# A change to a kernel

A Trainium2 kernel in raw Bass. Each change is traced through the code before it is run; then its result is given, and at the end why.

## The inputs

The reference program's inputs, by name, type and shape:

~~~text
x: float32 [8, 512, 512]
condB_theta: float32 [8]
condB_phi: float32 [8]
condB_t: float32 [8]
condB_safetyscore: float32 [8]
condB_gatescore: float32 [8]
L1_cond_W1: float32 [128, 512]
L1_cond_b1: float32 [512]
L1_cond_W2: float32 [512, 512]
L1_cond_b2: float32 [512]
L1_cond_Wsc: float32 [512, 512]
L1_cond_bsc: float32 [512]
L1_cond_Wsh: float32 [512, 512]
L1_cond_bsh: float32 [512]
L1_cond_gamma: float32 [512, 512]
L1_cond_beta: float32 [512, 512]
L1_cond_W_in: float32 [512, 512]
L1_cond_b_in: float32 [512]
L1_cond_W_out: float32 [512, 512]
L1_cond_b_out: float32 [512]
L2_cond_U: float32 [512, 32]
L2_cond_V: float32 [512, 32]
L2_cond_safety_bias: float32 [512]
L2_cond_gate_w1: float32 [128, 512]
L2_cond_gate_b1: float32 [128]
L2_cond_gate_w2: float32 [1, 128]
L2_cond_gate_b2: float32 [1]
L2_cond_resp_w: float32 [512, 32]
L2_cond_resp_b: float32 [512]
L3_cond_Wq: float32 [512, 512]
L3_cond_bq: float32 [512]
L3_cond_Wk: float32 [512, 512]
L3_cond_bk: float32 [512]
L3_cond_Wv: float32 [512, 512]
L3_cond_bv: float32 [512]
L3_cond_Wo: float32 [512, 512]
L3_cond_bo: float32 [512]
L3_cond_W1: float32 [512, 2048]
L3_cond_b1: float32 [2048]
L3_cond_W2: float32 [2048, 512]
L3_cond_b2: float32 [512]
L3_cond_gamma1: float32 [512]
L3_cond_beta1: float32 [512]
L3_cond_gamma2: float32 [512]
L3_cond_beta2: float32 [512]
~~~

## The kernel

This version passes the check below. Parts that the changes do not touch are left out, as marked.

~~~python
import itertools
import math
from contextlib import ExitStack
import numpy as np
import concourse.bass as bass
import concourse.mybir as mybir
from concourse.alu_op_type import AluOpType as ALU
F32 = mybir.dt.float32
F32R = mybir.dt.float32r
ACT = mybir.ActivationFunctionType
P = 128
B, S, D = 8, 512, 512
J = D // P
# ... lines 14 to 76 left out
def modulation_engines(nc, ctx, io, keep, psum):
# ... lines 78 to 222 left out
    def vector(dve, ahead):
# ... lines 224 to 287 left out
        def finish(b, jo):
            dve.wait_ge(product, J * AT[1, b] + jo + 1)
            xs = x[b % XSLOTS][:, jo, :]
            dve.scalar_tensor_tensor(xs, bank(J * AT[1, b] + jo), small(smalls, "b_out", jo), xs, ALU.add, ALU.add,
                                     accum_out=keep["pooled"][:, b, jo:jo + 1]).then_inc(result, 1)
# ... lines 293 to 295 left out
        def weight_low(k, raw, part=0, parts=1):
            at = slice(part * J * D // parts, (part + 1) * J * D // parts)
# ... lines 298 to 362 left out
        for k in range(B + 1):
# ... lines 364 to 373 left out
            if 0 < k < B - 1:
                finish(k - 1, 0)
# ... lines 376 to 383 left out
            if k >= B - 1:
                finish(k - 1, 0)
# ... lines 386 to 404 left out
            if k:
                finish(k - 1, 1)
# ... lines 407 to 409 left out
            if k:
                finish(k - 1, 2)
            if k == B - 1:
                finish(k - 1, 3)
# ... lines 414 to 434 left out
            if k and k != B - 1:
                finish(k - 1, 3)
# ... lines 437 to 1494 left out
                if at in (2, 6):
                    if at == 2:
                        modulation["freed"](pe, 42)
                    p_piece(0, (at - 2) // 2)
                    p_piece(0, (at - 2) // 2 + 1)
            if n == 14:
                if at in (1, 2):
                    if at == 1:
                        pe.wait_ge(steer_dve, 7)
                        pe.wait_ge(row_made, 6)
                    steer_piece(0, 2 * (at - 1))
                    steer_piece(0, 2 * (at - 1) + 1)
                if at == 7:
                    tokens_in(0, 0)
                    tokens_in(0, 1)
            if n == 15:
                if at == 1:
                    tokens_in(0, 2)
                    tokens_in(0, 3)
                if at in (5, 6):
                    tokens_back(0, 2 * (at - 5))
                    tokens_back(0, 2 * (at - 5) + 1)
        def slots(after):
            for n in SLOTS:
                for u in range(STEPS):
                    if 0 <= n < GROUPS:
                        score(n, u)
                    if turn_at(n, u):
                        turn(*turn_at(n, u))
                    if 0 <= n - 1 < GROUPS:
                        if u == 4:
                            context(n - 1, 0)
                        if u == 5:
                            context(n - 1, 1)
                            context(n - 1, 3)
                        if u == 6:
                            context(n - 1, 2)
                    beside(n, u)
                    after(n, u)
        return ahead, slots
    def wait_units(eng, n):
        eng.wait_ge(s_full, UNITS * (n + 1))
    def wait_exponentials(eng):
        eng.wait_ge(e_act, exps_until(GROUPS - 1, UNITS - 1))
    def wait_turns(eng):
        eng.wait_ge(t_full, len(TURNS) * GROUPS)
    def wait_turns_taken(eng):
        counts = TURN_TAKEN[-1][1]
        eng.wait_ge(t_act, counts["act"])
        eng.wait_ge(t_dve, counts["dve"])
    def wait_contexts(eng):
        eng.wait_ge(v_done, T * GROUPS)
    def wait_contexts_out(eng):
        eng.wait_ge(ctx_out, GROUPS)
    def wait_results(eng):
        wait_full(eng, ("wo", B - 1, J - 1))
    def wait_results_taken(eng):
        wait_taken(eng, ("wo", B - 1, J - 1))
    def wait_first(eng):
        eng.wait_ge(xl_set, J * (B + 1))
    def wait_projected(eng):
        wait_full(eng, ("k", B - 1, G - 1))
    def wait_split(eng):
        eng.wait_ge(xl_set, J * B)
    def wait_stacked(eng):
        wait_stack(eng, GROUPS - 1, range(HG))
    return {"sync": sync, "gpsimd": gpsimd, "vector": vector, "scalar": scalar, "tensor": tensor, "units": wait_units,
            "exponentials": wait_exponentials, "turns": wait_turns, "turns_taken": wait_turns_taken, "contexts": wait_contexts,
            "contexts_out": wait_contexts_out, "results": wait_results, "results_taken": wait_results_taken, "first": wait_first,
            "projected": wait_projected, "mask": mask, "split": wait_split, "stacked": wait_stacked, "st": st, "mv": mv, "var": var, "rstd": rstd}
HALF = M // 2
FACTORS = 7
A11, A12, A22, S4, S1, S2, S3 = range(FACTORS)
X11, T1, T2, T3, T4, X22, X21 = range(FACTORS)
PRODUCTS = {1: (A11, X11), 6: (S2, T2), 7: (S3, T3), 4: (A22, T4), 5: (S1, T1), 2: (A12, X21), 3: (S4, X22)}
PRODUCT_AT = {k: n for n, k in enumerate(PRODUCTS)}
PARTIALS = 5
SPLIT_ORDER = (X11, X22, X21, T1, T3, T2, T4)
SPLIT_AT = {i: n for n, i in enumerate(SPLIT_ORDER)}
RING = 3
START, MID, TOKENS, CENTRE = 4, 6, (7, 7, 8, 8), 10
# ... lines 1576 to 1583 stand in the diff
    return sum(k % RING == n % RING for k in LOADED if k <= n)
QUARTER = M // J
ACT_F, ACT_HI, ACT_LO, W2_AT, H1 = 0, TILE // 4, TILE // 4 * 3, TILE // 4 * 5, TILE // 4 * 5 + 6 * TILE
FIRST_STEPS = 4
def feed_forward_engines(nc, ctx, io, keep, psum, attention):
    smalls, ident, pb, late = keep["smalls"], keep["ident"], keep["pb"], keep["late"]
    st, mv, var, rstd = (attention[n] for n in ("st", "mv", "var", "rstd"))
    def sem(name):
        return ctx.enter_context(nc.semaphore("c_" + name))
    by_half = lambda a: a.rearrange("p n (j h) d -> p (n j) (h d)", h=2)
    w1_hi = [keep["stack"][n][:].rearrange("p (j h) t -> p j (h t)", h=2) for n in range(2)]
    w1_lo, w1_raw = ([by_half(keep[k][:, 2 * n:2 * n + 2, :, :]) for n in range(2)] for k in ("weights", "raw"))
    place = lambda name, n, dt: late(f"w2_{name}{n}", [P, QUARTER, D], dt, W2_AT + n * TILE)[:]
    w2_hi = [keep["w2_first"][:, 0, :, :]] + [place("hi", 2 * q - 1, F32R) for q in range(1, J)]
    w2_lo = [keep["w2_first"][:, 1, :, :]] + [place("lo", 2 * q - 2, F32R) for q in range(1, J)]
    w2_raw = [keep["samples"][:, 1, :, :]] + [place("raw", 2 * q - 2, F32) for q in range(1, J)]
    x, d, tok, base = keep["raw"][:, 4, :, :], keep["raw"][:, 5, :, :], keep["tokens"], keep["result"]
    h_hi, h_lo = (keep["normed"][:, J * part:J * (part + 1), :] for part in range(2))
    act_f = late("act", [P, S], F32, ACT_F)
    act_hi, act_lo = ([late(f"act_{n}{k}", [P, S], F32R, at + k * TILE // 4)[:] for k in range(2)]
                      for n, at in (("hi", ACT_HI), ("lo", ACT_LO)))
    rows_of = lambda a: a.rearrange("p n j d -> p (n j) d")
    ring = [keep["stack"][0][:], rows_of(keep["weights"][:, 0:2, :, :]), keep["stack"][1][:]]
    ring = [a.rearrange("p n d -> p (n d)")[:, 0:FACTORS * 4 * P].rearrange("p (a h k c) -> p a h k c", a=FACTORS, h=2, k=2) for a in ring]
    given = [attention["mask"][:], keep["early"][:]]
    given = [a.rearrange("p (k a c) -> p k a c", k=2, a=2) for a in given]
    whole_tile = keep["stack_f"][1][:, 7, :]
    partial = rows_of(keep["raw"][:, 2:4, :, :])[:, 6:8, :].rearrange("p n (h s) -> p (n h) s", h=2)
    u2, u3 = (partial[:, n, :] for n in (2, 3))
    beside_first = partial[:, 0:2, :]
    beside_0 = rows_of(keep["weights"][:, 2:4, :, :])
    beside_1 = late("h1", [P, 2 * FACTORS, S], F32R, H1)
    units = [lambda n: keep["normed"][:, n, :] if n < 2 * J else beside_0[:, n - 2 * J, :], lambda n: beside_1[:, n, :]]
    unit = lambda b, i, part: units[b % 2](2 * i + part)
    w1_ld, w2_ld = [sem(f"w1_ld{n}") for n in range(2)], [sem(f"w2_ld{n}") for n in range(J)]
    w1_hi_set, w1_lo_set, w2_hi_set, w2_lo_set = sem("w1_hi_set"), sem("w1_lo_set"), sem("w2_hi_set"), sem("w2_lo_set")
    x_ld, out_st = sem("x_ld"), sem("out_st")
    mid_set, base_set = sem("mid_set"), sem("base_set")
    tin_full, stat_set, mv_set, spread_full = sem("tin_full"), sem("stat_set"), sem("mv_set"), sem("spread_full")
    var_set, rstd_set, centred, normed = sem("var_set"), sem("rstd_set"), sem("centred"), sem("normed")
    h_set, sum_set, h_hi_set, h_lo_set = sem("h_set"), sem("sum_set"), sem("h_hi_set"), sem("h_lo_set")
    hidden_full, gelu_set, act_hi_set, act_lo_set = sem("hidden_full"), sem("gelu_set"), sem("act_hi_set"), sem("act_lo_set")
    added, summed, biased, gated = sem("added"), sem("summed"), sem("biased"), sem("gated")
    given_ld, factor_sum, factor_hi, factor_lo = sem("given_ld"), sem("factor_sum"), sem("factor_hi"), sem("factor_lo")
    factor_st, factor_ld = ([sem(f"factor_{n}{k}") for k in range(count)] for n, count in (("st", 2), ("ld", RING)))
    product_full, copied, partial_set, pair_gelu = sem("product_full"), sem("copied"), sem("partial_set"), sem("pair_gelu")
    hidden = lambda n: psum[:, 2 + n % 2, :]
    product_bank = lambda k: psum[:, 3 if k in (7, 2, 3) else 2, :].rearrange("p (h s) -> p h s", h=2)
    product_out = lambda k: product_bank(k)[:, int(k in (6, 5, 3)), :]
    total = lambda j: psum[:, (4, 5, 6, 1)[j], :]
    turn = lambda n: psum[:, 7 * (n % 2), :]
    chunk = lambda w, c: w[c // QUARTER][:, :, c % QUARTER * 2 * P:(c % QUARTER + 1) * 2 * P]
    w1_tile = lambda w, j, m: w[m // HALF][:, j, m % HALF * P:(m % HALF + 1) * P]
    w2_row = lambda w, m: w[m // QUARTER][:, m % QUARTER, :]
    block_of = {X11: (0, 0), T1: (0, 0), T3: (0, 1), X21: (1, 0), T4: (1, 0), X22: (1, 1), T2: (1, 1)}
    quadrant = lambda k, t: tok[:, 2 * k:2 * k + 2, S // 2 * t:S // 2 * (t + 1)]
    block = lambda i: quadrant(*block_of[i])
    by_block = lambda a: a.rearrange("p (j s) -> p j s", j=2)
    by_factor = lambda a: a.rearrange("p n d -> p (n d)").rearrange("p (a h k c) -> p a h k c", a=FACTORS, h=2, k=2)
    made_in = [ring[0], ring[1]] + [by_factor(beside_1[:, FACTORS * n:FACTORS * (n + 1), :]) for n in range(2)] + [
        by_factor(keep["normed"][:, 0:FACTORS, :])] * 2 + [ring[0], ring[1]]
    as_stored = lambda place: place.rearrange("p a h k c -> p (a h k c)").bitcast(F32)
    parts = (("a", 0, slice(0, 1), slice(A11, A11 + 1)), ("b", 1, slice(0, 2), slice(A12, A22 + 1)),
             ("d", 0, slice(0, 2), slice(S2, S3 + 1)), ("c", 1, slice(0, 2), slice(S4, S1 + 1)))
    made_of = lambda part: given[part[1]][:, :, part[2], :].rearrange("p k a c -> p a k c")
    def wait_stored(eng, pair):
        eng.wait_ge(factor_st[pair % 2], 16 * (sum(k % 2 == pair % 2 for k in MADE[:MADE_AT[pair] + 1])))
    def wait_place(eng, pair):
        if pair in (0, 1):
            eng.wait_ge(hidden_full, HALF)
        if pair in (2, 3):
            attention["results"](eng)
        if pair == 4:
            eng.wait_ge(hidden_full, M)
        if pair == 5:
            wait_stored(eng, 4)
        if pair in (6, 7):
            eng.wait_ge(product_full, FACTORS * (pair - RING + 1))
    def sync(sp):
        def after(at):
# ... lines 1664 to 1685 left out
        def pair_in(pair):
            if MADE_AT[pair]:
                sp.wait_ge(factor_lo, len(parts) * MADE_AT[pair])
# ... lines 1689 to 1691 left out
        def factors_out(pair):
            sp.wait_ge(factor_lo, len(parts) * (MADE_AT[pair] + 1))
            if MADE_AT[pair] > 1:
                wait_stored(sp, [k for k in MADE[:MADE_AT[pair]] if k % 2 == pair % 2][-1])
            sp.dma_start(io["w1_factors"][pair], as_stored(made_in[pair])).then_inc(factor_st[pair % 2], 16)
        def factors_in(n):
            if n < RING:
                sp.wait_ge(hidden_full, M)
            else:
                sp.wait_ge(product_full, FACTORS * (n - RING + 1))
            if n - RING in IN_PLACE:
                wait_stored(sp, n - RING)
            wait_stored(sp, n % HALF)
            sp.dma_start(as_stored(ring[n % RING]), io["w1_factors"][n % HALF]).then_inc(factor_ld[n % RING], 16)
        def samples():
# ... lines 1707 to 1727 left out
            for n in range(HALF + 1, HALF * (B - 1)):
                b, p = divmod(n - RING, HALF)
# ... lines 1730 to 1747 left out
    def vector(dve):
# ... lines 1749 to 1759 left out
        def factor_low(pair, n):
            dve.wait_ge(factor_hi, len(parts) * MADE_AT[pair] + n + 1)
            at, to = parts[n][3], made_in[pair]
            dve.tensor_tensor(to[:, at, 1, :, :], made_of(parts[n]), to[:, at, 0, :, :].bitcast(F32),
                              ALU.subtract).then_inc(factor_lo, 1)
        def factor_sums(pair):
            a11, a21, a12, a22 = (given[k][:, :, a, :] for k, a in ((0, 0), (0, 1), (1, 0), (1, 1)))
            at = 4 * MADE_AT[pair]
            dve.wait_ge(factor_lo, len(parts) * MADE_AT[pair] + 2)
# ... lines 1769 to 1815 left out
        def block_low(b, i):
            n = FACTORS * (b - 1) + SPLIT_AT[i] + 1
            dve.wait_ge(h_hi_set, n)
            dve.tensor_tensor(by_block(unit(b, i, 1)), block(i), by_block(unit(b, i, 0)).bitcast(F32), ALU.subtract).then_inc(h_lo_set, 1)
        def block_sums(b):
            x11, x12, x21, x22 = (quadrant(k, t) for k, t in ((0, 0), (0, 1), (1, 0), (1, 1)))
            dve.wait_ge(h_set, J * b)
            dve.wait_ge(h_lo_set, FACTORS * (b - 1) + 3)
            dve.tensor_tensor(x11, x12, x11, ALU.subtract).then_inc(sum_set, 1)
            dve.wait_ge(sum_set, 4 * (b - 1) + 1)
            dve.tensor_tensor(x12, x22, x12, ALU.subtract).then_inc(sum_set, 1)
            dve.wait_ge(sum_set, 4 * (b - 1) + 2)
            dve.tensor_tensor(x22, x22, x11, ALU.subtract).then_inc(sum_set, 1)
            dve.wait_ge(sum_set, 4 * (b - 1) + 3)
            dve.tensor_tensor(x21, x21, x22, ALU.subtract).then_inc(sum_set, 1)
        def split(n):
            k = n % 2
            if n >= 2:
                dve.wait_ge(added, n - 1)
            dve.wait_ge(act_hi_set, n + 1)
            dve.tensor_tensor(act_lo[k], act_f[:], act_hi[k].bitcast(F32), ALU.subtract).then_inc(act_lo_set, 1)
        def pair_low(pair, second):
            n = M + 2 * pair + (0 if second else 1)
            dve.wait_ge(added, n - 1)
            dve.wait_ge(act_hi_set, n + 1)
            dve.tensor_tensor(act_lo[n % 2], act_f[:], act_hi[n % 2].bitcast(F32), ALU.subtract).then_inc(act_lo_set, 1)
        def partial_of(pair, n):
            if n in (1, 3):
                dve.wait_ge(partial_set, PARTIALS * pair + n // 2 + 1)
            if n == 4:
                dve.wait_ge(partial_set, PARTIALS * pair + 3)
            if n == 3 and pair:
                dve.wait_ge(pair_gelu, 2 * pair)
            if n == 4:
                dve.wait_ge(pair_gelu, 2 * pair + 1)
            if n == 0:
                dve.wait_ge(copied, pair + 1)
            k = (6, 7, 5, 5, 3)[n]
            dve.wait_ge(product_full, FACTORS * pair + PRODUCT_AT[k] + 1)
            halves = whole_tile.rearrange("p (h s) -> p h s", h=2)
            out, got, other = ((u2, product_out(6), beside_first[:, 0, :]), (u3, product_out(7), u2),
                               (beside_first[:, 1, :], product_out(5), u2),
                               (halves, product_bank(5), u3.unsqueeze(1).to_broadcast([P, 2, S // 2])),
                               (halves, product_bank(3), beside_first))[n]
            dve.tensor_tensor(out, got, other, ALU.add).then_inc(partial_set, 1)
        def finish(b, j):
            dve.wait_ge(biased, J * b + j + 1)
            if j < J - 1:
                dve.wait_ge(summed, (J - 1) * b + j + 1)
            else:
                dve.wait_ge(added, M * (b + 1))
            dve.scalar_tensor_tensor(base[:, j, :], total(j), pb[:, b, GATE:GATE + 1], base[:, j, :], ALU.mult, ALU.add).then_inc(gated, 1)
        def step(m):
            if m + 1 < M:
                split(m + 1)
            weights_low(m)
            if m == START:
                start_result(0)
            if m == MID:
                add_attention(1)
            for t in range(T):
                if TOKENS[t] == m:
                    statistics(1, t)
            if m == CENTRE:
                centre(1)
            if m == CENTRE + 1:
                normalise(1)
            if m == CENTRE + 1 + 1:
                block_low(1, X11)
                block_low(1, X22)
                block_low(1, X21)
                block_sums(1)
            if m == CENTRE + 1 + 2:
                block_low(1, T1)
                block_low(1, T3)
                block_low(1, T2)
            if m == CENTRE + 1 + 3:
                block_low(1, T4)
            if m in STEP_PARTS:
                factors_low(*STEP_PARTS[m])
# ... lines 1896 to 1904 stand in the diff
                statistics(b + 1, 1)
            if more and p == 6:
                block_low(b + 1, X22)
                block_low(b + 1, X21)
            if more and p == 7:
# ... lines 1910 to 1916 stand in the diff
                add_attention(b + 1)
            if more and p == 5:
                normalise(b + 1)
            if more and p == 6:
                block_sums(b + 1)
            if n in EARLY_PARTS:
                factors_low(*EARLY_PARTS[n])
            if n + 1 < HALF * (B - 1):
                partial_of(n + 1, 2)
                partial_of(n + 1, 3)
            if more and p == 3:
                statistics(b + 1, 2)
                statistics(b + 1, 3)
            if more and p == 4:
                centre(b + 1)
            if more and p == 6:
                block_low(b + 1, T1)
                block_low(b + 1, T3)
                block_low(b + 1, T2)
            if n + 1 < HALF * (B - 1):
                pair_low(n + 1, True)
                partial_of(n + 1, 4)
            if n in LATE_PARTS:
                factors_low(*LATE_PARTS[n])
            if more and p == 5:
                block_low(b + 1, X11)
        def after(n, u):
            if (n, u) == (GROUPS, 4):
                w1_low(0)
            if (n, u) == (GROUPS, 5):
                w2_low(0)
            if (n, u) == (GROUPS, 7):
                w1_low(1)
            if (n, u) == (GROUPS, 9):
                w2_low(1)
            if (n, u) == (GROUPS, 10):
                split(0)
            if (n, u) in ((GROUPS + 1, 0), (GROUPS + 1, 9), (GROUPS + 1, 11), (GROUPS + 2, 1)):
                step(((GROUPS + 1, 0), (GROUPS + 1, 9), (GROUPS + 1, 11), (GROUPS + 2, 1)).index((n, u)))
        def samples():
            for m in range(FIRST_STEPS, M - 1):
                step(m)
            period(0, HALF - 1)
            for b in range(1, B):
                for p in range(HALF):
                    period(b, p)
            for j in range(J):
                finish(B - 1, j)
        return after, samples
    def scalar(act):
        def w1_high(c):
            if c % QUARTER == 0:
                act.wait_ge(w1_ld[c // QUARTER], 16)
                attention["units"](act, GROUPS - 2 + c // QUARTER)
            act.activation(chunk(w1_hi, c), chunk(w1_raw, c), ACT.Copy).then_inc(w1_hi_set, 1)
        def w2_high(m):
            if m % QUARTER == 0:
                act.wait_ge(w2_ld[m // QUARTER], 16)
            if m == 0:
                attention["stacked"](act)
            if m == QUARTER:
                attention["contexts"](act)
            if m == 3 * QUARTER:
                attention["results"](act)
            act.activation(w2_row(w2_hi, m), w2_row(w2_raw, m), ACT.Copy).then_inc(w2_hi_set, 1)
        def weights_high(m):
            if m % 2 and (m + 3) // 2 < HALF:
                w1_high((m + 3) // 2)
            if m + 2 < M:
                w2_high(m + 2)
        def factor_high(pair, n):
            if n == 0:
                act.wait_ge(given_ld, 32 * (MADE_AT[pair] + 1))
                wait_place(act, pair)
            if n == 2:
                act.wait_ge(factor_sum, 4 * (MADE_AT[pair] + 1))
            act.activation(made_in[pair][:, parts[n][3], 0, :, :], made_of(parts[n]), ACT.Copy).then_inc(factor_hi, 1)
        def factors_high(pair, stage):
            factor_high(pair, 2 * stage)
            factor_high(pair, 2 * stage + 1)
        def scale(b, j):
            act.wait_ge(normed, J * (b - 1) + j + 1)
            act.activation(tok[:, j, :], tok[:, j, :], ACT.Identity, bias=small(smalls, "beta2", j),
                           scale=small(smalls, "gamma2", j)).then_inc(h_set, 1)
        def block_high(b, i):
            if i == X11:
# ... lines 2003 to 2008 stand in the diff
                    act.wait_ge(product_full, FACTORS * HALF * (b - 2))
            elif i in (X22, X21):
                act.wait_ge(h_set, J * b)
            else:
                act.wait_ge(sum_set, 4 * (b - 1) + (T1, T3, T2, T4).index(i) + 1)
            act.activation(by_block(unit(b, i, 0)), block(i), ACT.Copy).then_inc(h_hi_set, 1)
        def gelu(n):
            if n == 0:
                attention["turns"](act)
            else:
                act.wait_ge(act_lo_set, n)
            act.wait_ge(hidden_full, n + 1)
            act.activation(act_f[:], hidden(n), ACT.Gelu, bias=small(smalls, "b1", n % M)).then_inc(gelu_set, 1)
            act.wait_ge(gelu_set, n + 1)
            if n >= 2:
                act.wait_ge(added, n - 1)
            act.activation(act_hi[n % 2], act_f[:], ACT.Copy).then_inc(act_hi_set, 1)
        def copy_first(pair):
            if pair:
                act.wait_ge(partial_set, PARTIALS * pair)
            act.wait_ge(product_full, FACTORS * pair + PRODUCT_AT[6] + 1)
            act.activation(beside_first[:, 0, :], product_out(1), ACT.Copy).then_inc(copied, 1)
        def pair_high(pair, second):
            at = 2 * pair + (0 if second else 1)
            act.wait_ge(act_lo_set, M + at)
            act.wait_ge(partial_set, PARTIALS * pair + (4 if second else 5))
            act.activation(act_f[:], whole_tile, ACT.Gelu, bias=small(smalls, "b1", 2 * pair % M + second)).then_inc(pair_gelu, 1)
            act.wait_ge(pair_gelu, at + 1)
            act.wait_ge(added, M + at - 1)
            act.activation(act_hi[at % 2], act_f[:], ACT.Copy).then_inc(act_hi_set, 1)
        def step(m):
            if m + 1 < M:
                gelu(m + 1)
            weights_high(m)
            if m == CENTRE + 1:
                for j in range(J):
                    scale(1, j)
            if m == CENTRE + 1 + 1:
                block_high(1, X11)
                block_high(1, X22)
                block_high(1, X21)
            if m == CENTRE + 1 + 2:
                block_high(1, T1)
                block_high(1, T3)
                block_high(1, T2)
                block_high(1, T4)
            if m in STEP_PARTS:
                factors_high(*STEP_PARTS[m])
        def period(b, p):
            n, more = HALF * (b - 1) + p, b and b + 1 < B
            if n >= 0:
                pair_high(n, False)
            if n + 1 < HALF * (B - 1):
                copy_first(n + 1)
            if n in EARLY_PARTS:
                factors_high(*EARLY_PARTS[n])
            if more and p == 5:
                for j in range(J):
                    scale(b + 1, j)
            if more and p == 6:
                block_high(b + 1, T1)
                block_high(b + 1, T3)
                block_high(b + 1, T2)
                block_high(b + 1, T4)
            if n + 1 < HALF * (B - 1):
                pair_high(n + 1, True)
            if n in LATE_PARTS:
                factors_high(*LATE_PARTS[n])
            if more and p == 5:
                block_high(b + 1, X11)
                block_high(b + 1, X22)
                block_high(b + 1, X21)
        def after(n, u):
            if (n, u) == (GROUPS, 2):
                w1_high(0)
                w2_high(0)
            if (n, u) == (GROUPS, 4):
                w1_high(1)
                w2_high(1)
            if (n, u) == (GROUPS, 9):
                gelu(0)
            if (n, u) in ((GROUPS, 11), (GROUPS + 1, 8), (GROUPS + 1, 10), (GROUPS + 2, 0)):
                step(((GROUPS, 11), (GROUPS + 1, 8), (GROUPS + 1, 10), (GROUPS + 2, 0)).index((n, u)))
        def samples():
            for m in range(FIRST_STEPS, M - 1):
                step(m)
            period(0, HALF - 1)
            for b in range(1, B):
                for p in range(HALF):
                    period(b, p)
        return after, samples
    def tensor(pe):
        def tokens(b, t):
            if t == 0:
                pe.wait_ge(mid_set, J * b)
                if b == 1:
                    attention["results_taken"](pe)
                else:
                    pe.wait_ge(normed, J * (b - 1))
            if t >= 2:
                pe.wait_ge(stat_set, T * (b - 1) + t - 1)
            for j in range(J):
                last = pe.transpose(turn(t)[:, j * P:(j + 1) * P], x[:, j, t * P:(t + 1) * P], ident[:])
            last.then_inc(tin_full, 1)
        def spread(b):
            pe.wait_ge(stat_set, T * b)
            pe.wait_ge(mv_set, T * b)
            for t in range(T):
                last = pe.transpose(turn(0)[:, t * P:(t + 1) * P], mv[:, t, 0:1].to_broadcast([P, P]), ident[:])
            last.then_inc(spread_full, 1)
            pe.wait_ge(rstd_set, b)
            for t in range(T):
                last = pe.transpose(turn(1)[:, t * P:(t + 1) * P], rstd[:, t:t + 1].to_broadcast([P, P]), ident[:])
            last.then_inc(spread_full, 1)
        def first_product(m):
            if m == 0:
                attention["exponentials"](pe)
                attention["first"](pe)
            if m % 2 == 0:
                pe.wait_ge(w1_lo_set, m // 2 + 1)
            if m >= 2:
                pe.wait_ge(gelu_set, m - 1)
            three_pass(pe, hidden(m), [(w1_tile(w1_hi, j, m), w1_tile(w1_lo, j, m), h_hi[:, j, :], h_lo[:, j, :])
# ... lines 2132 to 2142 stand in the diff
                else:
                    pe.wait_ge(gelu_set, M - int(k == 1))
            if k in (4, 2):
                pe.wait_ge(partial_set, PARTIALS * pair + (1 if k == 4 else 2))
            if pair % HALF == 0:
                pe.wait_ge(h_lo_set, FACTORS * (b - 1) + SPLIT_AT[i] + 1)
            x_hi, x_lo = by_half_tokens(unit(b, i, 0)), by_half_tokens(unit(b, i, 1))
            three_pass(pe, product_out(k), [(w[:, a, 0, c, :], w[:, a, 1, c, :], x_hi[:, c, :], x_lo[:, c, :])
                                            for c in range(2)]).then_inc(product_full, 1)
        by_half_tokens = lambda a: a.rearrange("p (j s) -> p j s", j=2)
        def second_product(n, m, *tiles):
            b, k = n // M, n % 2
            if tiles[0] == 0:
                if n == 0:
                    attention["turns_taken"](pe)
                    attention["contexts_out"](pe)
                if b == 0:
                    pe.wait_ge(w2_lo_set, m + 1)
                pe.wait_ge(act_lo_set, n + 1)
            for j in tiles:
                if n % M == 0 and b:
                    pe.wait_ge(gated, J * (b - 1) + j + 1)
                at = slice(j * P, (j + 1) * P)
                last = three_pass(pe, total(j), [(w2_row(w2_hi, m)[:, at], w2_row(w2_lo, m)[:, at], act_hi[k], act_lo[k])],
                                  start=n % M == 0, stop=n % M == M - 1)
                if n % M == M - 1 and j < J - 1:
                    last.then_inc(summed, 1)
            if tiles[-1] == J - 1:
                last.then_inc(added, 1)
        def step(m):
            first_product(m + 1)
            if m + 2 < M:
                second_product(m, m, *range(J))
            for t in range(T):
                if TOKENS[t] == m:
                    tokens(1, t)
            if m == CENTRE - 1:
                spread(1)
        def period(b, p):
            more = b and b + 1 < B
            n, at = HALF * (b - 1) + p + 1, M * b + 2 * p
            m = (2 * p, 2 * p + 1) if b == 0 else (2 * p + 1, 2 * p)
            first = n < HALF * (B - 1)
            if first:
                product(n, 1)
                product(n, 6)
            second_product(at, m[0], 0, 1)
            if first:
                product(n, 7)
            second_product(at, m[0], 2, 3)
            if more and p == 3:
                tokens(b + 1, 2)
                tokens(b + 1, 3)
            if more and p == 4:
                spread(b + 1)
            if first:
                product(n, 4)
                product(n, 5)
            second_product(at + 1, m[1], 0, 1)
            if first:
                product(n, 2)
                product(n, 3)
            second_product(at + 1, m[1], 2, 3)
            if more and p == 2:
                tokens(b + 1, 0)
                tokens(b + 1, 1)
        def after(n, u):
            if (n, u) == (GROUPS, 7):
                first_product(0)
            if (n, u) == (GROUPS, 9):
                first_product(1)
            if (n, u) in ((GROUPS + 1, 7), (GROUPS + 1, 9), (GROUPS + 1, 11)):
                m = ((GROUPS + 1, 7), (GROUPS + 1, 9), (GROUPS + 1, 11)).index((n, u))
                second_product(m, m, *range(J))
                first_product(m + 2)
            if (n, u) == (GROUPS + 2, 7):
                second_product(FIRST_STEPS - 1, FIRST_STEPS - 1, *range(J))
        def samples():
            for m in range(FIRST_STEPS, M - 1):
                step(m)
# ... lines 2223 to 2368 left out
~~~

## The check

Each version is built for the chip and then run in the instruction-level simulator with its race detector on. The run must end, and the outputs must be finite and agree with the reference within bounds. A version can fail by a data race, a semaphore race, a deadlock, NaN or inf, wrong values, a read of memory that it has not written, or a refusal by the build. The simulator fills memory that was never written with NaN and refuses most reads of bytes that still belong to an earlier tile. The race detector takes semaphore waits and drains, with what follows from them, as order. Queue order serves between TensorE's matmuls and transposes, except in the row-tile case below; on another engine it does not order a compute instruction's write after an earlier compute instruction's read, whatever the distance. It also counts as data races, when nothing orders them, two engines on one PSUM bank and 32-partition quadrant, reads included; two matmuls from different row tiles of one tiling mode into one bank and quadrant; and two Pool instructions in which different Q7 cores both read or both write the same 16 partitions, the cores being counted from each operand's start partition. A wait on an engine's compute instruction covers its earlier compute instructions. Most reads of SBUF or PSUM bytes last written under another tensor's name are refused, padding included.

## Change 1, to the kernel above

~~~diff
--- before.py
+++ after.py
@@ -1576,8 +1576,8 @@
 MADE = (2, 3, 0, 1, 4, 5, 6, 7)
 MADE_AT = {pair: n for n, pair in enumerate(MADE)}
 STEP_PARTS = {4: (2, 0), 5: (2, 1), 6: (3, 0), 7: (3, 1), 8: (0, 0), 9: (0, 1), 11: (1, 0), 12: (1, 1)}
-EARLY_PARTS = {-1: (4, 0), 0: (4, 1), 2: (5, 1), 4: (6, 1), 5: (7, 0)}
-LATE_PARTS = {1: (5, 0), 3: (6, 0), 5: (7, 1)}
+EARLY_PARTS = {-1: (4, 0), 0: (4, 1), 2: (5, 1), 4: (6, 1), 5: (7, 1)}
+LATE_PARTS = {1: (5, 0), 3: (6, 0), 4: (7, 0)}
 IN_PLACE = (0, 1, 6, 7)
 LOADED = [n for n in range(HALF * (B - 1)) if n not in IN_PLACE]
 def loads_of(n):
@@ -1896,9 +1896,9 @@
         def period(b, p):
             n, more = HALF * (b - 1) + p, b and b + 1 < B
             if p == 0:
-                for j in range(J):
-                    finish(b - 1, j)
-            if n >= 0:
+                finish(b - 1, 0)
+                finish(b - 1, 1)
+            elif n >= 0:
                 pair_low(n, False)
             if more and p == 3:
                 statistics(b + 1, 0)
@@ -1910,7 +1910,12 @@
                 block_low(b + 1, T4)
             if n + 1 < HALF * (B - 1):
                 partial_of(n + 1, 0)
+                if p == 0:
+                    finish(b - 1, 2)
+                    finish(b - 1, 3)
                 partial_of(n + 1, 1)
+                if p == 0:
+                    pair_low(n, False)
             if b and p == 1:
                 start_result(b)
             if more and p == 2:
@@ -2003,6 +2008,8 @@
                 act.wait_ge(h_set, J * (b - 1) + 2)
                 if b == 1:
                     attention["results"](act)
+                    wait_stored(act, 2)
+                    wait_stored(act, 3)
                 elif b == 2:
                     act.wait_ge(hidden_full, M)
                 else:
@@ -2132,11 +2139,11 @@
                                        for j in range(J)]).then_inc(hidden_full, 1)
         def product(pair, k):
             b, (a, i), w = 1 + pair // HALF, PRODUCTS[k], ring[pair % RING]
-            if k == 1:
-                if pair in IN_PLACE:
-                    pe.wait_ge(factor_lo, len(parts) * (MADE_AT[pair] + 1))
-                else:
-                    pe.wait_ge(factor_ld[pair % RING], 16 * loads_of(pair))
+            if pair in IN_PLACE:
+                if k in (1, 6, 5):
+                    pe.wait_ge(factor_lo, len(parts) * MADE_AT[pair] + {1: 1, 6: 3, 5: 4}[k])
+            elif k == 1:
+                pe.wait_ge(factor_ld[pair % RING], 16 * loads_of(pair))
             if k in (1, 7):
                 if pair:
                     pe.wait_ge(partial_set, PARTIALS * pair - int(k == 1))
~~~

### Trace

1. Hunks, in order.
 - Part tables: (7,0) moves from early n=5 to late n=4; (7,1) moves from late 5 to early 5. Touches `factor_hi`, `factor_lo`, `factor_sum`, `given`, ring[1].
 - DVE `period` head: at p=0 only `finish(b-1,0)` and `finish(b-1,1)` stay; `pair_low(n,False)` leaves. Banks 4, 5; `gated`, `act_lo_set`.
 - DVE `period` middle: at p=0 `finish` 2 and 3 (banks 6, 1) go after `partial_of(n+1,0)`; `pair_low` goes after `partial_of(n+1,1)`.
 - ACT `block_high(1,X11)`: adds waits on `factor_st[0]` and `factor_st[1]`.
 - PE `product`: the in-place wait of base+4 at k=1 becomes base+1, +3, +4 at k=1, 6, 5.

2. Sizes. `period(0, HALF - 1)` must give n=-1, and p runs to 7, so HALF=8 and M=16. For b=1..7, p=0 gives n=8(b-1), so n is 0 to 48 and n+1≤49<56. The guarded block always runs at p=0, so no `finish` or `pair_low` is lost. For period(0,7), n=-1 and p=7: nothing from the `elif` runs, as before.

3. Does the new DVE order deadlock at b=1, n=0? PE has passed period(0,7): its products of pair 0 need the partials that DVE made there. `finish(0,0)` and `finish(0,1)` need `summed` 1 and 2, from m=15 tiles 0, 1. PE period(1,0) issues product(1,1), product(1,6), then `second_product(16,·,0,1)`, which waits `act_lo_set`≥17 and `gated`≥1, 2. The 17th `act_lo_set` is `pair_low(0,True)` (n=M+0), already done in period(0,7), so the moved `pair_low` is not needed there.

4. `partial_of(1,0)` waits `copied`≥2 and `product_full`≥9. ACT runs `pair_high(0,False)` first: `act_lo_set`≥17, `partial_set`≥5, `added`≥16. The last comes from `second_product(15,...)`, which depends on no `finish` of this period. Then `copy_first(1)` needs product(1,6) at most, which PE issues before any `gated` wait. No cycle.

5. `finish(0,2)` and `finish(0,3)` wait `summed`≥3 and `added`≥16, both met. PE meanwhile issues product(1,7) (`partial_set`≥5) and then tiles 2, 3 on `gated`≥3, 4. `partial_of(1,1)` needs `product_full`≥10, which is product 7, ahead of those tiles. Then `pair_low(0,False)` (index 17) waits `added`≥16 and `act_hi_set`≥18, and raises `act_lo_set` to 18, exactly what `second_product(17,·,0,1)` waits for. ACT `pair_high(1,True)` waits `act_lo_set`≥18 also, later in its queue. At b=4 (n=24) all numbers shift by the same strides; at b=7 (n=48) finish(6,·) and pair 49 behave alike. The order holds.

6. Are the moved accesses ordered? `act_f` is rewritten by `pair_high(n+1,True)` only after `act_lo_set`≥M+2(n+1). `act_lo[1]` is rewritten after `added`≥Mb, so its reader, second_product index Mb-1, is done. u2's write in `partial_of(n+1,0)` against older DVE reads: `copied` was raised after `act.wait_ge(partial_set, PARTIALS * pair)`, covering partials 0 to 4 of pair n.

7. PSUM. `finish` reads banks 4, 5, 6, 1; PE restarts each total only past its own `gated` value. Bank 2 is read by ACT in `copy_first`, then by DVE after `copied`; PE's product 4 waits `partial_set` base+1. Bank 3 is read by partial 1 and product 2 waits base+2. The Trainium skill's PSUM page says different engines collide on one bank and quadrant even with reads; each pair here is separated by a semaphore.

8. PE's split wait. `parts` order is a (A11), b (A12, A22), d (S2, S3), c (S4, S1). Product order is 1 (A11), 6 (S2), 7 (S3), 4 (A22), 5 (S1), 2 (A12), 3 (S4). k=1 needs count 1; k=6 needs 3, which also covers A22 and A12; k=5 needs 4, covering S4. `factor_low` increments follow `factor_hi` of the same part, so both halves are covered. Bases are 8, 12, 24, 28 for pairs 0, 1, 6, 7. Concurrent writes go to other `a` indices: at k=6 reading index 5, only 3:5 may still be written. Disjoint bytes. The body of `factors_low` is left out; its call order is assumed to mirror `factors_high`.

9. Does anything lean on the removed base+4 at k=1? `product_full`≥7(pair+1), used by `factors_in` and `wait_place`, includes product 3, after the k=5 wait. The non-in-place branch keeps its `factor_ld` wait at k=1.

10. Pair 7 earlier. `factor_high(7,0)` waits `given_ld`≥256 and `wait_place`: `product_full`≥35, pairs 0 to 4. At late n=4 ACT has passed `pair_high(5,True)`, which needs pair 5's partial 3, so 35 is met. `pair_in(7)` waits `factor_lo`≥28; (6,1) at early 4 supplies the 28th. If sync has `factors_in(8)` (`product_full`≥42) ahead, PE reaches 42 without late work: DVE's `partial_of(5,4)` already needed product(5,3).

11. Could ACT and DVE cross? Late 4: ACT does high a, b; DVE does low and sums. Early 5: ACT, after copy_first(6), needs `factor_sum`≥32, made by DVE in late 4; DVE's low d, c need those highs. Both queues keep (7,0) before (7,1). What remains is whether the unseen sync queue puts something that waits on period 5 ahead of `pair_in(7)`; those lines are left out, and the printed ones show no such wait.

12. The new ACT waits. made_in[2] and [3] are the halves of `beside_1`, which `unit(1,...)` overwrites. `wait_stored(act,2)` is 16 on `factor_st[0]`; pair 3 gives 16 on `factor_st[1]`. Could another store meet them? factors_out(0) and (1) first wait for stores 2 and 3, so increments are ordered. Could the waits hang? The passing kernel overwrote these bytes under the race detector, so the stores already had to complete before that ACT write by some chain not using PE's later products. The waits restate that order and add no cycle.

13. Stores of pairs 4 and 5 out of `normed` against `block_high(2,X11)`: `factors_in(5)` waits store 5, PE's product(5,1) waits that load, and ACT has passed pair 6's partials before the write. Untouched by the moved parts.

14. Weighing. No fault follows from the printed lines. The riskiest new access is PE reading in-place factors before all parts are made, closed by `{1: 1, 6: 3, 5: 4}[k]` matching the part order. The remaining risk is a hang through the unseen sync order for `pair_in(7)`. The forecast is a pass.

Verdict before the run: it passes the check (chance of passing: 77 in 100).

### Result

The version passed the check.

## Why change 1 passed

A near version failed with a data race:

~~~text
RaceCondition: Single-core race (core 0)
WRITE(k_h1_111) without proper synchronization with prior op READ(k_h1_111) that updates c_factor_st1 to 16, but this WRITE only waited on c_factor_st1 >= 0. The prior op is SDMA packets on HWDGE queue of SP (qSPDynamicHW) engines 0,1,2,3,4,5,6,7,8,9,10,11,12,13,14,15 (#486 on engine 0).
Prior Instruction I-752 :  SP DMACopy wait:S[c_factor_lo]>=8 out=[dt.float32@w1_factors_set+1376256:[[3584, 128], [1, 3584]]] in=[dt.float32@k_h1_111_set+3584:[[7168, 128], [1, 3584]]] queue=qSPDynamicHW mode=Copy oob_is_err=True cce_op=AluOpType.bypass single_packet=False ant_dge_precooked=True  update:S[c_factor_st1]+=16
[cut]
~~~

From that version to this one:

~~~diff
--- before.py
+++ after.py
@@ -1576,5 +1576,5 @@
 MADE = (2, 3, 0, 1, 4, 5, 6, 7)
 MADE_AT = {pair: n for n, pair in enumerate(MADE)}
-STEP_PARTS = {4: (2, 0), 5: (2, 1), 6: (3, 0), 7: (3, 1), 8: (0, 0), 9: (0, 1), 13: (1, 0), 14: (1, 1)}
+STEP_PARTS = {4: (2, 0), 5: (2, 1), 6: (3, 0), 7: (3, 1), 8: (0, 0), 9: (0, 1), 11: (1, 0), 12: (1, 1)}
 EARLY_PARTS = {-1: (4, 0), 0: (4, 1), 2: (5, 1), 4: (6, 1), 5: (7, 1)}
 LATE_PARTS = {1: (5, 0), 3: (6, 0), 4: (7, 0)}
@@ -2009,4 +2009,6 @@
                 if b == 1:
                     attention["results"](act)
+                    wait_stored(act, 2)
+                    wait_stored(act, 3)
                 elif b == 2:
                     act.wait_ge(hidden_full, M)
@@ -2138,9 +2140,9 @@
         def product(pair, k):
             b, (a, i), w = 1 + pair // HALF, PRODUCTS[k], ring[pair % RING]
-            if k == 1:
-                if pair in IN_PLACE:
-                    pe.wait_ge(factor_lo, len(parts) * (MADE_AT[pair] + 1))
-                else:
-                    pe.wait_ge(factor_ld[pair % RING], 16 * loads_of(pair))
+            if pair in IN_PLACE:
+                if k in (1, 6, 5):
+                    pe.wait_ge(factor_lo, len(parts) * MADE_AT[pair] + {1: 1, 6: 3, 5: 4}[k])
+            elif k == 1:
+                pe.wait_ge(factor_ld[pair % RING], 16 * loads_of(pair))
             if k in (1, 7):
                 if pair:
~~~

The weakest place is the reuse of `beside_1`. Pairs 2 and 3 are made in its halves, stored by SP with `factors_out`, and then overwritten when `block_high(1, X11)`, `block_high(1, X22)` and `block_high(1, X21)` run in ACT step 12. The near version's message names the prior op: the SP copy of pair 3 out of `k_h1_111` at offset 3584, waiting `factor_lo` >= 8 and raising `c_factor_st1` to 16. The write "only waited on c_factor_st1 >= 0". The writer is cut off; likely it is one of those block writes into the second half.

The near version put `(1, 0)` and `(1, 1)` at steps 13 and 14. ACT's wait on `given_ld` >= 128 for pair 1 then came after the block writes. With `11: (1, 0)`, as in the passing kernel, that wait comes first. It likely carried the order through SP's queue, but those SP lines are not printed. This version also adds `wait_stored(act, 2)` and `wait_stored(act, 3)`, each a wait for 16, so both stores are complete. The kernel before this change has steps 11 and 12 without these waits and passed, so its order was enough there; the waits together with steps 13 and 14 were not run.

The deciding rule comes from the code and the message. The Trainium skill's DMA page agrees: only the full 16 means that the data has landed.

PE's early reads are kept safe by `{1: 1, 6: 3, 5: 4}[k]`, which matches the order of `parts`.

On a chip. No chip run of this version is shown, and a pass in the simulator leaves that open.

The trace in hindsight. The decisive step is 12: it finds both stores in the halves of `beside_1`, sees the waits for 16 and checks that no other store can meet them. It takes the old order from the fact that the passing kernel passed, and does not name the likely carrier, pair 1's `given_ld` wait at step 11.

Step 2 reaches a right value by an argument that does not hold: n=-1 cannot give "so HALF=8", because HALF*(0-1)+HALF-1 is -1 for every HALF. The value 8 follows from the eight pairs in `MADE`, with `n % HALF` choosing the stored one.

Steps 8, 10, 11 and 12 lean on left-out lines: `factors_low`, the sync order and the stores' place in it. The pass settles the feared hang around `pair_in(7)` in the simulator.

To carry over. When a producer's parts are rescheduled around a write that reuses a buffer still being stored by DMA, check that the overwriting engine waits for that store's full 16, directly or through a wait that still precedes the write.
